# A change to a kernel

A Trainium2 kernel in raw Bass for eight cores. Each change is traced through the code before it is run; then its result is given, and at the end why.

## The inputs

From the reference program:

~~~python
kernel_name = 'mk_prb_d1_jaxref_2048_fada21'
def setup_inputs(seed: int = 0):
    np.random.seed(seed)
    _w = jnp.asarray
    def _L0_attn_setup():
        import jax, jax.numpy as jnp
        import numpy as np
        H = 2048
        I = 4096
        N = 128
        HEADS = 64
        P = 64
        K = 4
        CHUNK = 256
        DT_MIN, DT_MAX = (0.0, 100.0)
        EPS = 1e-05
        def segsum(x):
            T = x.shape[-1]
            cs = jnp.cumsum(x, axis=-1)
            d = cs[..., :, None] - cs[..., None, :]
            mask = jnp.tril(jnp.ones((T, T), dtype=bool))
            return jnp.where(mask, d, -jnp.inf)
        key = jax.random.key(seed)
        ks = jax.random.split(key, 8)
        return {'hidden_states': jax.random.normal(ks[0], (2, 4096, H), jnp.float32), 'in_proj_w': jax.random.normal(ks[1], (2 * (I + N) + HEADS, H), jnp.float32) * 0.02, 'conv_w': jax.random.normal(ks[2], (I + 2 * N, 1, K), jnp.float32) * 0.2, 'conv_b': jax.random.normal(ks[3], (I + 2 * N,), jnp.float32) * 0.02, 'dt_bias': jax.random.uniform(ks[4], (HEADS,), jnp.float32), 'A_log': jnp.log(jax.random.uniform(ks[5], (HEADS,), jnp.float32, 1.0, 16.0)), 'D': jnp.ones((HEADS,), jnp.float32), 'norm_w': jnp.ones((I,), jnp.float32), 'out_proj_w': jax.random.normal(ks[6], (H, I), jnp.float32) * 0.02}
    _L0_attn_in = _L0_attn_setup()
    def _L0_ffn_setup():
        import jax, jax.numpy as jnp
        import numpy as np
        D = 2048
        H_TOTAL = 8192
        E = 8
        K = 2
        HE = H_TOTAL // E
        B, S = (2, 2048)
        key = jax.random.key(seed)
        ks = jax.random.split(key, 8)
        scale_up = 1.0 / np.sqrt(D)
        scale_dn = 1.0 / np.sqrt(HE)
        return {'x': jax.random.normal(ks[0], (B, S, D), dtype=jnp.float32), 'Wg1': jax.random.normal(ks[1], (E, D), dtype=jnp.float32) * 0.02, 'Wg2': jax.random.normal(ks[2], (E, E), dtype=jnp.float32) * 0.2, 'Wup': jax.random.uniform(ks[3], (E, HE, D), dtype=jnp.float32, minval=-scale_up, maxval=scale_up), 'bup': jax.random.uniform(ks[4], (E, HE), dtype=jnp.float32, minval=-scale_up, maxval=scale_up), 'Wdown': jax.random.uniform(ks[5], (E, D, HE), dtype=jnp.float32, minval=-scale_dn, maxval=scale_dn), 'bdown': jax.random.uniform(ks[6], (E, D), dtype=jnp.float32, minval=-scale_dn, maxval=scale_dn)}
    _L0_ffn_in = _L0_ffn_setup()
    _d = {
        "L0_attn_hidden_states": _L0_attn_in["hidden_states"],
        "L0_attn_in_proj_w": _L0_attn_in["in_proj_w"],
        "L0_attn_conv_w": _L0_attn_in["conv_w"],
        "L0_attn_conv_b": _L0_attn_in["conv_b"],
        "L0_attn_dt_bias": _L0_attn_in["dt_bias"],
        "L0_attn_A_log": _L0_attn_in["A_log"],
        "L0_attn_D": _L0_attn_in["D"],
        "L0_attn_norm_w": _L0_attn_in["norm_w"],
        "L0_attn_out_proj_w": _L0_attn_in["out_proj_w"],
        "L0_ffn_Wg1": _L0_ffn_in["Wg1"],
        "L0_ffn_Wg2": _L0_ffn_in["Wg2"],
        "L0_ffn_Wup": _L0_ffn_in["Wup"],
        "L0_ffn_bup": _L0_ffn_in["bup"],
        "L0_ffn_Wdown": _L0_ffn_in["Wdown"],
        "L0_ffn_bdown": _L0_ffn_in["bdown"],
    }
    _x0 = _d["L0_attn_hidden_states"]
    _d["L0_attn_hidden_states"] = jax.random.normal(jax.random.fold_in(jax.random.key(seed), 1), (8, 2048, 2048), dtype=_x0.dtype)
    del _x0
    return _d
~~~

## The kernel

This version passes the check below. Parts that the changes do not touch are left out, as marked.

~~~python
import contextlib
import numpy as np
import concourse.bass as bass
import concourse.mybir as mybir
from concourse.bass_utils import run_bass_kernel_spmd
F32 = mybir.dt.float32
BF16 = mybir.dt.bfloat16
I32 = mybir.dt.int32
AF = mybir.ActivationFunctionType
ALU = mybir.AluOpType
AX = mybir.AxisListType
T = 2048
# ... lines 13 to 19 left out
CH = 128
NCH = T // CH
# ... lines 22 to 29 left out
NBLK = (2 * T + EXP * 127) // 128
# ... lines 31 to 41 left out
class Kernel:
# ... lines 43 to 45 left out
    def sem(self, name):
        return self.stack.enter_context(self.nc.semaphore(name))
# ... lines 48 to 51 left out
    def sb(self, name, shape, dt, scope=None, side=None):
        st = scope if scope is not None else self.stack
        if side is None:
            return st.enter_context(self.nc.sbuf_tensor(name, list(shape), dt))
        return st.enter_context(self.nc.sbuf_tensor(name, list(shape), dt, side=side))
    def build(self):
# ... lines 58 to 77 left out
        self.tril_h = self.din("tril", [128, 128])
        self.bdn_h = self.din("bdn", [EXP, D])
        self.negHE_h = self.din("negHE", [24, 8 * CH])
        self.one3_h = self.din("one3", [3, CH])
# ... lines 82 to 86 left out
        self.csA_h = self.dint("csA", [NCH, 3, NH, CH], BF16)
        self.csB_h = self.dint("csB", [NCH, NH, 3, CH], BF16)
# ... lines 89 to 95 left out
        self.id16 = self.sb("id16", [128, 128], BF16)
        self.tril = self.sb("tril_s", [128, 128], F32)
# ... lines 98 to 109 left out
        self.pall = self.stack.enter_context(nc.psum_tensor("psumAll", [128, 4096], F32))
        self.pb = [self.pall[:, i * 512:(i + 1) * 512] for i in range(8)]
# ... lines 112 to 143 left out
    def scan_inputs(self):
# ... lines 145 to 150 left out
        self.gg = [carve(256, True) for b in range(2)]
        self.w16 = [carve(128) for b in range(2)]
        self.dl = [carve(CH)[0:27] for b in range(4)]
        self.dr = [carve(1024)[0:27] for b in range(3)]
# ... lines 155 to 167 left out
        self.s_x = [self.sem(f"xc_loaded{b}") for b in range(2)]
# ... lines 169 to 175 left out
    def load_cols(self, e, fs):
        b = fs % 2
        e.dma_start(self.ea[b], self.eag_h[0, fs]).then_inc(self.s_cst[b], 16)
        e.dma_start(self.gg[b], self.eag_h[1, fs]).then_inc(self.s_cst[b], 16)
        e.dma_start(self.w16[b], self.w_h[fs]).then_inc(self.s_cst[b], 16)
    def load_dl(self, e, k):
        fs, c = divmod(k, NCH)
        e.dma_start(self.dl[k % 4][0:24, :],
                    self.csB_h[c, fs * 8:fs * 8 + 8].rearrange("h i l -> (h i) l")
                    ).then_inc(self.s_dl[k % 4], 16)
    def load_dr(self, e, k):
        fs, c = divmod(k, NCH)
        e.dma_start(self.dr[k % 3][24:27, :].rearrange("i (h l) -> i h l", h=8),
                    self.csA_h[c, :, fs * 8:fs * 8 + 8, :]).then_inc(self.s_dr[k % 3], 16)
    def load_x(self, e, g):
        fs, cq = divmod(g, 4)
        t0 = (cq % 2) * 512
        e.dma_start(self.xc[g % 2].rearrange("p (j x) -> p j x", j=4),
                    self.xg_h[4 * fs:4 * fs + 4, cq // 2, :, t0:t0 + 512].rearrange(
                        "j p x -> p j x")).then_inc(self.s_x[g % 2], 16)
    def load_z(self, e, k):
        fs, c = divmod(k, NCH)
        e.dma_start(self.z16[k % 3],
                    self.zs_h[c * CH:(c + 1) * CH, fs * 512:(fs + 1) * 512]
# ... lines 200 to 202 left out
        for y, sem, c in ((ya, self.s_ya[b], t), (yb, self.s_yb[b], NTT + t)):
# ... lines 204 to 208 left out
    def phase1(self):
        nc, pb = self.nc, self.pb
        st = contextlib.ExitStack()
# ... lines 212 to 226 left out
        s_x = [self.sem(f"x_loaded{b}") for b in range(3)]
# ... lines 228 to 249 left out
        def sync(e):
            e.dma_start(xt[0][:, :], self.x_h[0:128, :]).then_inc(s_x[0], 16)
            e.dma_start(wg1v, self.wg1_h.rearrange("p (k e) -> p k e", k=KT)).then_inc(s_c, 16)
            e.dma_start(self.idf[:, :], self.idf_h).then_inc(s_c, 16)
            for t in range(1, 3):
                e.dma_start(xt[t][:, :], self.x_h[t * 128:(t + 1) * 128, :]).then_inc(s_x[t], 16)
# ... lines 256 to 261 left out
            for t in range(NTT):
                if t + 3 < NTT:
                    e.wait_ge(s_ap, t + 1)
                    e.dma_start(xt[t % 3][:, :], self.x_h[(t + 3) * 128:(t + 4) * 128, :]
                                ).then_inc(s_x[t % 3], 16)
# ... lines 267 to 277 left out
        def pool(e):
            e.dma_start(self.id16[:, :], self.idf_h).then_inc(s_i16, 16)
# ... lines 280 to 285 left out
        def vector(e):
            def stats(t):
                e.wait_ge(s_x[t % 3], 16 * (t // 3 + 1))
# ... lines 289 to 294 left out
            def nb(t):
                e.wait_ge(s_rs, t + 1)
                e.scalar_tensor_tensor(lnst[:, t * 8 + 4:t * 8 + 5], lnst[:, t * 8:t * 8 + 1],
                                       -1.0, lnst[:, t * 8 + 3:t * 8 + 4],
                                       ALU.mult, ALU.mult).then_inc(s_nb, 1)
# ... lines 300 to 309 left out
            def sub_lo(t):
# ... lines 311 to 314 left out
                e.tensor_tensor(lo[b][:, :], xnf[b][:, :], hi[b][:, :],
                                ALU.subtract).then_inc(s_lo, 1)
# ... lines 317 to 331 left out
            e.tensor_tensor(wsmv[:, :, 72:80], wg1v, wsmv[:, :, 64:72],
                            ALU.subtract).then_inc(s_prep, 1)
# ... lines 334 to 385 left out
        def tensor(e):
            def transposes(t, src, bank, s_in, s_ev, s_out):
                e.wait_ge(s_in, t + 1)
                for j in range(2):
# ... lines 390 to 392 left out
                    for k in range(8):
                        c = 8 * j + k
                        m = e.transpose(pv[:, k * 128:(k + 1) * 128],
                                        src[:, c * 128:(c + 1) * 128], self.id16[:, :])
# ... lines 397 to 441 left out
    def phase2(self):
        nc, pb, pall = self.nc, self.pb, self.pall
        st = contextlib.ExitStack()
# ... lines 445 to 534 left out
        def bc(x, n):
            return x.unsqueeze(2).broadcast_to([128, x.shape[1], n])
        def bm(x, n):
            return x.unsqueeze(1).broadcast_to([128, n, x.shape[1]])
# ... lines 539 to 590 left out
        def conv_bank(n, b2):
            return (0, 2, 5)[conv_set(n)] + b2
        def half_psum(n):
            c0 = conv_bank(n, 0) * 512
            return pall[:, c0:c0 + 1024]
        def sync(e):
# ... lines 597 to 601 left out
            e.dma_start(self.tril[:, :], self.tril_h).then_inc(s_k, 16)
# ... lines 603 to 658 left out
        def pool(e):
# ... lines 660 to 676 left out
            for n in range(1, NHALF):
# ... lines 678 to 690 left out
                if n == 40:
                    e.wait_ge(s_sp, 16 * 24)
                    e.wait_ge(s_gw, 32)
                    for b in range(4):
                        e.dma_start(self.dl[b][24:27, :], self.one3_h).then_inc(self.s_one, 16)
                    for b in range(3):
                        e.dma_start(self.dr[b][0:24, :], self.negHE_h).then_inc(self.s_neg, 16)
# ... lines 698 to 712 left out
        def tensor(e):
            def transposes(n):
# ... lines 715 to 720 left out
                for t in range(8):
                    m = e.transpose(pv[:, t * 128:(t + 1) * 128], src[:, t * 128:(t + 1) * 128],
                                    self.id16[:, :])
# ... lines 724 to 733 left out
            def small(name):
# ... lines 735 to 751 left out
                elif name in ("cs0", "cs1"):
                    e.wait_ge(s_r, r(0, "lm"))
                    m = colsum(self.tril[:, :], int(name[2]))
# ... lines 755 to 766 left out
            def rows_t(n):
# ... lines 768 to 771 left out
                for k in range(8):
                    c = 8 * j + k
                    m = e.transpose(pv[:, k * 128:(k + 1) * 128],
                                    xg[b % 2][:, c * 128:(c + 1) * 128], self.id16[:, :])
                m.then_inc(s_t, 1)
            def hid_t(b):
# ... lines 778 to 780 left out
                for k in range(8):
                    m = e.transpose(pv[:, k * 128:(k + 1) * 128],
                                    h16[b % 2][:, k * 128:(k + 1) * 128], self.id16[:, :])
                m.then_inc(s_h, 1)
            def up(u):
# ... lines 786 to 792 left out
                e.matmul(bank[:, :], self.eqT[:, b:b + 1].broadcast_to([16, 128]),
# ... lines 794 to 804 left out
            for n in range(NHALF):
# ... lines 806 to 810 left out
                for b2 in range(2):
                    t0 = hf * HT + b2 * 512
                    for k in range(KT):
                        m = e.matmul(pb[conv_bank(n, b2)][:, :],
# ... lines 815 to 817 left out
                    if b2 == 0:
# ... lines 819 to 925 left out
        def vector(e):
# ... lines 927 to 929 left out
            def conv(n):
# ... lines 931 to 935 left out
                for kk in (2, 1, 0):
# ... lines 937 to 939 left out
                    if hf == 1:
                        e.wait_ge(s_hl, 4 * j + s)
                        e.scalar_tensor_tensor(
                            cb[:, 0:s], hl[:, 3 - s:3], convw[:, j * 4 + kk:j * 4 + kk + 1],
                            cb[:, 0:s], ALU.mult, ALU.add).then_inc(s_hl, 1)
                    if hf == 1 and kk == 0:
                        e.wait_ge(s_hl, 4 * j + 4)
                    e.scalar_tensor_tensor(
                        cb[:, s:HT], ps[:, 0:HT - s], convw[:, j * 4 + kk:j * 4 + kk + 1],
                        cb[:, s:HT], ALU.mult, ALU.add).then_inc(s_cd, 1)
            def split(name, b):
# ... lines 951 to 956 left out
                e.tensor_tensor(rr[:, 0:512], pb[7][:, :], o[:, 0], ALU.subtract
# ... lines 958 to 961 left out
                e.tensor_tensor(rr[:, 512:1024], rr[:, 0:512], o[:, 1], ALU.subtract
# ... lines 963 to 970 left out
            def top_two():
# ... lines 972 to 978 left out
                e.tensor_tensor(v, ge, cst[:, C_DESC:C_DESC + 128], ALU.mult).then_inc(s_r, 1)
# ... lines 980 to 984 left out
                e.scalar_tensor_tensor(L2, oh1, -1e30, L, ALU.mult, ALU.add).then_inc(s_r, 1)
# ... lines 986 to 990 left out
                e.tensor_tensor(v, ge, cst[:, C_DESC:C_DESC + 128], ALU.mult).then_inc(s_r, 1)
# ... lines 992 to 997 left out
                e.tensor_tensor(dif, m1, m2, ALU.subtract).then_inc(s_r, 1)
            def slot_numbers():
# ... lines 1000 to 1003 left out
                e.tensor_tensor_scan(incl, cst[:, C_KEEP:C_KEEP + 128], totE, 0.0,
                                     ALU.mult, ALU.add).then_inc(s_r, 1)
                w("incl")
                e.tensor_tensor(excl, incl, totE, ALU.subtract).then_inc(s_r, 1)
# ... lines 1008 to 1012 left out
                e.tensor_tensor_scan(binc, cst[:, C_ONE:C_ONE + 8], nb, 0.0,
                                     ALU.mult, ALU.add).then_inc(s_r, 1)
                w("binc")
                e.tensor_tensor(base, binc, nb, ALU.subtract).then_inc(s_r, 1)
                w("base")
                e.scalar_tensor_tensor(et(sbase), bc(base, 16), 128.0, et(excl),
                                       ALU.mult, ALU.add).then_inc(s_r, 1)
# ... lines 1020 to 1024 left out
                e.tensor_tensor(q1, slots, oh1, ALU.mult).then_inc(s_r, 1)
                w("q1")
                e.tensor_reduce(slf[:, 0:16], te(q1), AX.X, ALU.add).then_inc(s_r, 1)
                e.tensor_tensor(q2, slots, oh2, ALU.mult).then_inc(s_r, 1)
# ... lines 1029 to 1032 left out
            def block_keys():
                e.wait_ge(s_ra, ra(0, "th"))
                e.tensor_scalar(self.wts[:, 0:16], th, 0.5, 0.5, ALU.mult, ALU.add
                                ).then_inc(s_r, 1)
                e.tensor_scalar(self.wts[:, 16:32], th, -0.5, 0.5, ALU.mult, ALU.add
                                ).then_inc(s_r, 1)
                w("w2")
                e.tensor_tensor(te(sco), te(oh1), bc(self.wts[:, 0:16], 8), ALU.mult
                                ).then_inc(s_r, 1)
                e.tensor_tensor(te(q1), te(oh2), bc(self.wts[:, 16:32], 8), ALU.mult
# ... lines 1043 to 1047 left out
                e.tensor_tensor(nee, ne8, cst[:, C_EP1:C_EP1 + 8], ALU.mult).then_inc(s_r, 1)
# ... lines 1049 to 1053 left out
                e.tensor_tensor(p3, c3, bm(nee, NBLK), ALU.mult).then_inc(s_r, 1)
# ... lines 1055 to 1057 left out
                e.tensor_scalar(key, eb1, 1.0, None, ALU.subtract).then_inc(s_r, 1)
# ... lines 1059 to 1063 left out
                e.tensor_scalar(nchg, chg, -FAR, FAR, ALU.mult, ALU.add).then_inc(s_r, 1)
                w("nchg")
                e.scalar_tensor_tensor(ix, key, 128.0, nchg, ALU.mult, ALU.add).then_inc(s_r, 1)
# ... lines 1067 to 1069 left out
            def slot_blocks():
                bio = cst[:, C_BIO:C_BIO + NBLK + 1]
                e.tensor_scalar(sdiv, slf, 1.0 / 128, None, ALU.mult).then_inc(s_r, 1)
# ... lines 1073 to 1076 left out
                e.tensor_tensor(oh39, ge40[:, :, 0:NBLK], ge40[:, :, 1:NBLK + 1], ALU.subtract
# ... lines 1078 to 1080 left out
                e.scalar_tensor_tensor(pos, blk1, -128.0, slf, ALU.mult, ALU.add
                                       ).then_inc(s_r, 1)
                e.tensor_scalar(vals[:, :, 0:NBLK], oh39, cst[:, C_PIX:C_PIX + 1], None,
                                ALU.mult).then_inc(s_r, 1)
                for i in range(2):
                    e.tensor_tensor(vals[:, 16 * i:16 * i + 16, NBLK:2 * NBLK],
                                    oh39[:, 16 * i:16 * i + 16, :],
                                    bc(cst[:, C_T16:C_T16 + 16], NBLK), ALU.mult
# ... lines 1089 to 1103 left out
            def expert_bias():
# ... lines 1105 to 1110 left out
                e.scalar_tensor_tensor(self.bup[:, :], buph, cst[0:16, C_LOM:C_LOM + 1], bupf,
                                       ALU.mult, ALU.add).then_inc(s_r, 1)
            def step_sizes():
# ... lines 1114 to 1118 left out
                e.scalar_tensor_tensor(heads(aa), heads(dt), -1.0, bm(eA, NCH),
                                       ALU.mult, ALU.mult).then_inc(s_r, 1)
# ... lines 1121 to 1128 left out
            def gate_u(u):
# ... lines 1130 to 1133 left out
                e.scalar_tensor_tensor(h16[b % 2][:, h * 512:(h + 1) * 512], ut[h], 1.0,
                                       pb[5 + h][:, :], ALU.add, ALU.mult).then_inc(s_uh, 1)
            e.wait_ge(s_k, 128)
            logits_in()
            for n in range(NHALF):
# ... lines 1139 to 1148 left out
                if n == 4:
                    block_keys()
                if n == 5:
                    slot_blocks()
                if n == 6:
                    slot_places()
                    expert_bias()
                if n == small_at["tk"]:
                    slot_tokens()
                    step_sizes()
                if n == small_at["cs0"]:
                    copy_sum("cs0", csS[:, 0:512])
                if n == small_at["cl0"]:
                    copy_sum("cl0", clS[:, 0:512])
                if n == small_at["cs1"]:
                    copy_sum("cs1", csS[:, 512:1024])
                if n == small_at["cl1"]:
                    copy_sum("cl1", clS[:, 512:1024])
                    w("cl1c")
                    e.tensor_tensor(dsx, clS, csS, ALU.subtract).then_inc(s_r, 1)
                if n == 18:
                    e.wait_ge(s_ra, ra(0, "ds"))
                    e.tensor_tensor(by_group(w16s), from_heads(dt), from_heads(dsx), ALU.mult
                                    ).then_inc(s_r, 1)
                    e.tensor_tensor(csm, csS, lnd, ALU.subtract).then_inc(s_r, 1)
                for i, name in enumerate(("A0", "A1", "B0", "B1")):
                    if n == small_at[name]:
                        split(name, i)
        with nc.Block() as block:
            block.tensor(tensor)
            block.vector(vector)
            block.scalar(scalar)
            block.gpsimd(pool)
            block.sync(sync)
        st.close()
    def phase3(self):
        nc, pb, pall = self.nc, self.pb, self.pall
        st = contextlib.ExitStack()
        btok = self.btok
        ea, gg, w16, dl, dr, xc = self.ea, self.gg, self.w16, self.dl, self.dr, self.xc
        hd, z16, zt, y, sq = self.hd, self.z16, self.zt, self.y, self.sq
        s_dl, s_dr, s_x, s_zl, s_hd = self.s_dl, self.s_dr, self.s_x, self.s_zl, self.s_hd
        wz = [self.late, self.sb("wzs1", [128, KT * 512], BF16, st)]
# ... lines 1192 to 1198 stand in the diff
        ygs = [self.sb(f"ygs{b}", [128, 512], BF16, st) for b in range(3)]
        Mt = [self.sb(f"Mt{b}", [128, 1024], BF16, st) for b in range(3)]
        Xd = [self.sb(f"Xd{b}", [128, 512], BF16, st) for b in range(2)]
        yg = [self.sb(f"yg{b}", [128, 512], BF16, st) for b in range(2)]
# ... lines 1203 to 1209 stand in the diff
        s_zt = self.sem("z_tanh")
        s_zs = self.sem("z_gated")
        s_yo = self.sem("yoff_matmul")
        s_st = self.sem("state_matmul")
        s_yd = self.sem("ydiag_matmul")
        s_yt = self.sem("yg_transposed")
        s_e1 = self.sem("yoff_scaled")
        s_xd = self.sem("Xd_done")
        s_df = self.sem("skip_factors")
        s_xD = self.sem("XD_done")
        s_pg = self.sem("state_decayed")
        s_pa = self.sem("state_added")
        s_p16 = self.sem("state_cast")
        s_y = self.sem("y_done")
        s_yg = self.sem("y_gated")
        s_sq = self.sem("y_squared")
        s_nwh = self.sem("nw_halved")
        s_ye = self.sem("ygT_evicted")
        s_ygst = [self.sem(f"ygT_stored{b}") for b in range(3)]
        s_dn = self.sem("down_matmul")
        s_de = self.sem("down_evicted")
        s_ys = [self.sem(f"rows_stored{b}") for b in range(4)]
        NI = 8 * NCH
        NDU = 4 * NBLK
        NZ0 = 2 * NCH
        D0, D1, DQ = 4, 112, 45
        def downs(k):
            if k < D0 or k >= D1:
                return range(0)
            if k < NZ0:
                w = NZ0 - D0
                return range(DQ * (k - D0) // w, DQ * (k - D0 + 1) // w)
            w = D1 - NZ0
            return range(DQ + (NDU - DQ) * (k - NZ0) // w,
                         DQ + (NDU - DQ) * (k - NZ0 + 1) // w)
        def first_downs(k):
            dn = list(downs(k))
            return dn[:(len(dn) + 1) // 2], dn[(len(dn) + 1) // 2:]
        def n_state(k):
            return (k // NCH) * (NCH - 1) + k % NCH
        def n_off(k):
            return (k // NCH) * (NCH - 1) + k % NCH - 1
        def n_decay(k):
            return (k // NCH) * (NCH - 2) + k % NCH - 1
        def hq(x, k):
            fs, c = divmod(k, NCH)
            return x[fs % 2][:, c * 8:c * 8 + 8].unsqueeze(2).broadcast_to([128, 8, PP])
        def hq4(x, k):
            fs, c = divmod(k, NCH)
            return x[fs % 2][:, c * 8:c * 8 + 8].rearrange("p (j h) -> p j h", j=4).unsqueeze(
                3).broadcast_to([128, 4, 2, PP])
        def bth(x):
            return x.rearrange("p (h q) -> p h q", h=8)
        def x_item(k):
            return xc[(k // 4) % 2].rearrange("p (j t c) -> p j t c", j=4, t=4)[:, :, k % 4, :]
        LATE = 7 * NCH + 5
        ring = []
        for k in range(NI):
            d1, d2 = first_downs(k)
            ring += [("d", n) for n in d1 + d2]
            if k >= 1:
                ring.append(("t", k - 1))
        ring.append(("t", NI - 1))
        place = {job: i for i, job in enumerate(ring)}
        def ring_bank(job):
            return pb[6 + place[job] % 2]
        def ring_free(e, job):
            i = place[job]
            if i >= 2:
                kind, n = ring[i - 2]
                if kind == "d":
                    e.wait_ge(s_de, n + 1)
                else:
                    e.wait_ge(s_ye, 4 * (n + 1))
        def sync(e):
            def store_y(k):
                fs, c = divmod(k, NCH)
                e.wait_ge(s_ye, 4 * (k + 1))
                e.dma_start(self.ygt_h[c, :, fs * 512:(fs + 1) * 512], ygs[k % 3][:, :]
                            ).then_inc(s_ygst[k % 3], 16)
            def store_rows(n):
                b, u = divmod(n, 4)
                e.wait_ge(s_de, n + 1)
                e.dma_start(self.ys_h[b * 128:(b + 1) * 128, u * 512:(u + 1) * 512],
                            yst[n % 4][:, :]).then_inc(s_ys[n % 4], 16)
            for b in range(2):
                e.wait_ge(self.s_xst[b], 16 * 32)
            for k in range(NI):
                fs, c = divmod(k, NCH)
                if k % 4 == 0 and k + 4 < NI:
                    if k >= 4:
                        e.wait_ge(s_yd, k)
                    self.load_x(e, k // 4 + 1)
                if c == 4 and fs < 7:
                    if fs >= 1:
                        e.wait_ge(s_y, fs * NCH)
                    self.load_cols(e, fs + 1)
                if k + 2 < NZ0:
                    if k >= 1:
                        e.wait_ge(s_yg, k)
                    self.load_z(e, k + 2)
                for n in downs(k):
                    if n >= 1:
                        store_rows(n - 1)
# ... lines 1314 to 1319 stand in the diff
                    e.wait_ge(s_zm, 5 * NCH)
# ... lines 1321 to 1327 stand in the diff
                e.wait_ge(s_ygst[b], 16 * len(range(b, NI, 3)))
            for b in range(4):
                e.wait_ge(s_ys[b], 16 * (NDU // 4))
        def pool(e):
            row = e.alloc_register("last_expert_row3")
# ... lines 1333 to 1343 stand in the diff
                        e.wait_ge(s_dn, n)
                        e.indirect_dma_start(
                            self.w_piece(u), None, self.wdn_h[u],
                            bass.IndirectOffsetOnAxis(self.wi[:, b + 1:b + 2], 0),
                            bounds_check=row, oob_is_err=False).then_inc(self.s_wd[u], 16)
                if k % NCH == 0 and 3 <= k // NCH <= 6:
                    fs = k // NCH + 1
                    e.wait_ge(s_zm, NCH * (fs - 3))
                    e.dma_start(wz[fs % 2][:, :], self.wz_h[fs]).then_inc(self.s_wz[fs % 2], 16)
                if 40 <= k < 112 and k % 3 == 0:
                    n = (k - 40) // 3
                    o, q = divmod(n, 8)
                    cols = slice(q * 2048, (q + 1) * 2048)
                    e.dma_start(self.wob_h[o, :, cols], self.wo_h[1 + o, :, cols]
                                ).then_inc(self.s_wob[o], 16)
                if k == LATE:
                    e.wait_ge(s_zm, 5 * NCH)
                    for b in range(4):
                        e.wait_ge(s_ys[b], 16 * (NDU // 4))
                    self.gather_rows(e, slot, 0, self.ya0, self.yb0)
                if k == D1:
                    e.wait_ge(s_dn, NDU)
                    for h in range(2):
                        e.dma_start(self.wbuf[h][:, :], self.wo_h[0, :, h * 8192:(h + 1) * 8192]
                                    ).then_inc(self.s_wo[0], 16)
        def tensor(e):
            def gram(c):
                if c >= 1:
                    e.wait_ge(s_gm, c)
                e.matmul(pb[0][:, 0:128], self.bct[:, c * CH:(c + 1) * CH],
                         self.bct[:, T + c * CH:T + (c + 1) * CH],
                         start=True, stop=True).then_inc(s_g, 1)
            def decay(k):
                e.wait_ge(s_dl[k % 4], 16 * (k // 4 + 1))
                e.wait_ge(s_dr[k % 3], 16 * (k // 3 + 1))
# ... lines 1379 to 1391 stand in the diff
                n = k - NZ0
                e.wait_ge(self.s_wz[fs % 2], 16 * (fs // 2 + 1))
                if n >= 1:
                    e.wait_ge(s_zs, n)
                for j in range(KT):
                    m = e.matmul(pb[0][:, :], self.xnT[:, j, c * CH:(c + 1) * CH],
                                 wz[fs % 2][:, j * 512:(j + 1) * 512],
                                 start=(j == 0), stop=(j == KT - 1))
                m.then_inc(s_zm, 1)
            def yoff(k):
                c = k % NCH
                i = n_off(k)
                e.wait_ge(s_p16, i + 1)
                if i >= 1:
                    e.wait_ge(s_e1, i)
                e.matmul(pb[3][:, :], self.bct[:, T + c * CH:T + (c + 1) * CH],
                         P16[i % 2][:, :], start=True, stop=True).then_inc(s_yo, 1)
            def state(k):
                c = k % NCH
                i = n_state(k)
                e.wait_ge(s_xd, i + 1)
                if i >= 1:
                    e.wait_ge(s_pa, i)
                e.matmul(pb[4][:, :], btok[:, c * 128:(c + 1) * 128], Xd[i % 2][:, :],
                         start=True, stop=True).then_inc(s_st, 1)
            def ydiag(k):
                e.wait_ge(s_m, k + 1)
                e.wait_ge(s_x[(k // 4) % 2], 16 * (k // 8 + 1))
                e.wait_ge(s_xD, k + 1)
                if k >= 1:
                    e.wait_ge(s_y, k)
                e.matmul(pb[5][:, :], self.id16[:, :], XD[k % 2][:, :], start=True, stop=False)
                x = x_item(k)
                for h in range(8):
                    m = e.matmul(pb[5][:, h * PP:(h + 1) * PP],
                                 Mt[k % 3][:, h * CH:(h + 1) * CH],
                                 x[:, h // 2, (h % 2) * PP:(h % 2 + 1) * PP],
                                 start=False, stop=(h == 7))
                m.then_inc(s_yd, 1)
            def down(n):
                b, u = divmod(n, 4)
                e.wait_ge(self.s_wd[u], 16 * (b + 1))
                if u == 0:
                    e.wait_ge(s_hd[b % 2], 16 * (b // 2 + 1))
                ring_free(e, ("d", n))
                bank = ring_bank(("d", n))
                w = self.w_piece(u)
                for j in range(8):
                    m = e.matmul(bank[:, :], hd[b % 2][:, j * 128:(j + 1) * 128],
                                 w[:, j * 512:(j + 1) * 512], start=(j == 0), stop=(j == 7))
                m.then_inc(s_dn, 1)
            def ygt(k):
                e.wait_ge(s_yg, k + 1)
                ring_free(e, ("t", k))
                pv = ring_bank(("t", k))[:, 0:256].bitcast(BF16)
                for j in range(4):
                    m = e.transpose(pv[:, j * 128:(j + 1) * 128],
                                    yg[k % 2][:, j * 128:(j + 1) * 128], self.id16[:, :])
# ... lines 1450 to 1456 stand in the diff
                c = k % NCH
                d1, d2 = first_downs(k)
                if k + 1 < NI:
                    decay(k + 1)
                if k + 1 < NCH:
                    gram(k + 1)
                if c >= 1:
                    yoff(k)
                if c < NCH - 1:
                    state(k)
                for n in d1:
                    down(n)
                ydiag(k)
                if NZ0 <= k + 1 < NI:
                    zgroup(k + 1)
                for n in d2:
                    down(n)
                if k >= 1:
                    ygt(k - 1)
            ygt(NI - 1)
        def scalar(e):
            def tanh_z(k):
                n = k - NZ0
                e.wait_ge(s_zm, n + 1)
                if n >= 2:
                    e.wait_ge(s_zs, n - 1)
                e.activation(zt[n % 2], pb[0][:, :], AF.Tanh, scale=0.5
                             ).then_inc(s_zt, 1)
            def square(k):
                fs, c = divmod(k, NCH)
                e.wait_ge(s_y, k + 1)
                if k >= 1:
                    e.wait_ge(s_sq, k)
# ... lines 1490 to 1496 stand in the diff
            def cast(k):
                i = n_state(k)
                e.wait_ge(s_pa, i + 1)
                if i >= 2:
                    e.wait_ge(s_yo, i - 1)
                e.activation(P16[i % 2][:, :], P32[:, :], AF.Copy).then_inc(s_p16, 1)
            def evict_down(n):
                e.wait_ge(s_dn, n + 1)
                if n >= 4:
                    e.wait_ge(s_ys[n % 4], 16 * (n // 4))
                e.activation(yst[n % 4][:, :], ring_bank(("d", n))[:, :], AF.Copy, scale=0.5
                             ).then_inc(s_de, 1)
            def evict_ygt(k):
                fs = k // NCH
                e.wait_ge(s_yt, k + 1)
                if k == 0:
                    e.wait_ge(s_nwh, 1)
                if k >= 3:
                    e.wait_ge(s_ygst[k % 3], 16 * (k // 3))
                pv = ring_bank(("t", k))[:, 0:256].bitcast(BF16)
                for j in range(4):
                    e.activation(ygs[k % 3][:, j * 128:(j + 1) * 128],
                                 pv[:, j * 128:(j + 1) * 128], AF.Copy,
                                 scale=self.nwcol[:, fs * 4 + j:fs * 4 + j + 1]
                                 ).then_inc(s_ye, 1)
            dexp(0)
            for k in range(NI):
                d1, d2 = first_downs(k)
                if k == 1:
                    for b in range(2):
                        e.wait_ge(self.s_xst[b], 16 * 32)
                if k >= NZ0:
                    tanh_z(k)
                if k + 1 < NI:
                    dexp(k + 1)
                if k + 3 < NI:
                    self.load_dl(e, k + 3)
                    self.load_dr(e, k + 3)
                if k % NCH < NCH - 1:
                    cast(k)
                for n in d1:
                    evict_down(n)
                square(k)
                for n in d2:
                    evict_down(n)
                if k >= 1:
                    evict_ygt(k - 1)
            evict_ygt(NI - 1)
        def vector(e):
            def skip_factors(fs):
                if fs == 0:
                    e.wait_ge(self.s_dc, 16)
                if fs >= 2:
                    e.wait_ge(s_xD, NCH * (fs - 1))
# ... lines 1551 to 1565 stand in the diff
                                ALU.mult).then_inc(s_gm, 1)
            def mask(k):
                c = k % NCH
                mt = Mt[k % 3][:, :].rearrange("p (h l) -> p h l", h=8)
                e.wait_ge(s_ex, k + 1)
                e.wait_ge(s_gm, min(k, NCH - 1) + 1)
                e.tensor_tensor(mt, mt, Gm[:, c * CH:(c + 1) * CH].unsqueeze(1)
                                .broadcast_to([128, 8, CH]), ALU.mult).then_inc(s_m, 1)
            def xdec(k):
                i = n_state(k)
                e.wait_ge(s_x[(k // 4) % 2], 16 * (k // 8 + 1))
                e.wait_ge(self.s_cst[(k // NCH) % 2], 48 * (k // (2 * NCH) + 1))
                if i >= 2:
                    e.wait_ge(s_st, i - 1)
                e.tensor_tensor(Xd[i % 2][:, :].rearrange("p (j h q) -> p j h q", j=4, h=2),
                                x_item(k).rearrange("p j (h q) -> p j h q", h=2),
                                hq4(w16, k), ALU.mult).then_inc(s_xd, 1)
            def gate_z(k):
                n = k - NZ0
                e.wait_ge(s_zt, n + 1)
                e.wait_ge(s_yg, k - 2)
                e.scalar_tensor_tensor(z16[k % 3], zt[n % 2], 1.0, pb[0][:, :],
                                       ALU.add, ALU.mult).then_inc(s_zs, 1)
            def scale_off(k):
                i = n_off(k)
                e.wait_ge(s_yo, i + 1)
                if k >= 2:
                    e.wait_ge(s_sq, k - 1)
# ... lines 1594 to 1603 stand in the diff
                if k % NCH >= 1:
                    e.wait_ge(s_pg, n_decay(k) + 1)
                    e.tensor_tensor(P32[:, :], P32[:, :], pb[4][:, :], ALU.add
                                    ).then_inc(s_pa, 1)
                else:
                    if i >= 1:
                        e.wait_ge(s_p16, i)
                    e.tensor_copy(P32[:, :], pb[4][:, :]).then_inc(s_pa, 1)
            def add_y(k):
                yb = y[k % 2]
                e.wait_ge(s_yd, k + 1)
                if k % NCH >= 1:
                    e.wait_ge(s_e1, n_off(k) + 1)
                    e.tensor_tensor(yb, yb, pb[5][:, :], ALU.add).then_inc(s_y, 1)
                else:
                    if k >= 2:
                        e.wait_ge(s_sq, k - 1)
                        e.wait_ge(s_yg, k - 1)
                    e.tensor_copy(yb, pb[5][:, :]).then_inc(s_y, 1)
            def gate_y(k):
                e.wait_ge(s_y, k + 1)
                if k >= NZ0:
                    e.wait_ge(s_zs, k - NZ0 + 1)
                else:
                    e.wait_ge(s_zl[k % 3], 16 * (k // 3 + 1))
                if k >= 2:
# ... lines 1630 to 1651 stand in the diff
                    gram_mask(k + 1)
                if c < NCH - 1:
                    add_state(k)
                if k + 1 < NI and (k + 1) % NCH < NCH - 1:
                    xdec(k + 1)
                add_y(k)
# ... lines 1658 to 1665 stand in the diff
            block.tensor(tensor)
            block.vector(vector)
            block.scalar(scalar)
            block.gpsimd(pool)
            block.sync(sync)
        st.close()
    def phase4(self):
        nc, pb = self.nc, self.pb
        st = contextlib.ExitStack()
        wo = [None] + [self.sb(f"wo{s}", [128, 32 * 512], BF16, st) for s in range(1, 4)]
        ygc = [self.ygc0, self.sb("ygc1", [128, I4], BF16, st)[:, :], self.bct[:, :]]
        acc = [self.sb(f"acc{b}", [128, D], F32, st) for b in range(3)]
        ya = [self.ya0, self.sb("ya1", [128, D], BF16, st)[:, :]]
        yb = [self.yb0, self.sb("yb1", [128, D], BF16, st)[:, :]]
        scoT = self.btok[0:EXP, :]
        bdn16 = self.sb("bdn16", [EXP, D], BF16, st)
        rst = self.sb("rst", [128, NTT], F32, st)
        s_sc = self.sem("scoT_loaded")
        s_bd = self.sem("bdn_loaded")
        s_rs = self.sem("rms_sum")
        s_ra = self.sem("rms_act")
        s_yg, s_ya, s_yb = self.s_ygc, self.s_ya, self.s_yb
        s_x = [self.sem(f"xres_loaded{b}") for b in range(3)]
        s_bm = self.sem("bias_matmul")
        s_be = self.sem("bias_added")
        s_ad = self.sem("rows_added")
        s_om = self.sem("out_matmul")
        s_of = self.sem("out_final")
        s_ost = [self.sem(f"out_stored{b}") for b in range(3)]
        order = [(t, s) for s in range(4) for t in range(3)]
        order += [(t, s) for t in range(3, NTT) for s in range(4)]
        def wo_block(s, j):
            if s == 0:
                return self.wbuf[j // 16][:, (j % 16) * 512:(j % 16 + 1) * 512]
            return wo[s][:, j * 512:(j + 1) * 512]
        place = {ts: n for n, ts in enumerate(order)}
        def sync(e):
            def load(t):
                e.wait_ge(s_om, place[(t - 3, 3)] + 1)
                e.dma_start(ygc[t % 3], self.ygt_h[t]).then_inc(s_yg[t % 3], 16)
                e.wait_ge(s_ost[t % 3], 16 * (t // 3))
                e.dma_start(acc[t % 3][:, :], self.x_h[t * 128:(t + 1) * 128, :]
                            ).then_inc(s_x[t % 3], 16)
            e.dma_start(ygc[1], self.ygt_h[1]).then_inc(s_yg[1], 16)
            e.dma_start(scoT.rearrange("e (t c) -> e t c", t=NTT),
                        self.scoh_h.rearrange("(t e) c -> e t c", t=NTT)).then_inc(s_sc, 16)
            e.dma_start(acc[0][:, :], self.x_h[0:128, :]).then_inc(s_x[0], 16)
            e.dma_start(ygc[2], self.ygt_h[2]).then_inc(s_yg[2], 16)
            for t in range(1, 3):
                e.dma_start(acc[t][:, :], self.x_h[t * 128:(t + 1) * 128, :]
                            ).then_inc(s_x[t], 16)
# ... lines 1717 to 1743 left out
        def vector(e):
            def prep(t):
                b = t % 2
                ab = acc[t % 3]
                e.wait_ge(s_x[t % 3], 16 * (t // 3 + 1))
# ... lines 1749 to 1755 left out
                e.scalar_tensor_tensor(ab[:, :], ya[b], self.wts[:, t:t + 1], ab[:, :],
                                       ALU.mult, ALU.add).then_inc(s_ad, 1)
                e.wait_ge(s_yb[b], 16 * (t // 2 + 1))
                e.wait_ge(s_ad, 2 * t + 1)
                e.scalar_tensor_tensor(ab[:, :], yb[b], self.wts[:, NTT + t:NTT + t + 1],
                                       ab[:, :], ALU.mult, ALU.add).then_inc(s_ad, 1)
            def final(n):
# ... lines 1763 to 1766 left out
                e.scalar_tensor_tensor(acc[t % 3][:, sl], pb[n % 4][:, :], rst[:, t:t + 1],
                                       acc[t % 3][:, sl], ALU.mult, ALU.add).then_inc(s_of, 1)
# ... lines 1769 to 1818 left out
def shared_weights(inputs):
# ... lines 1820 to 1863 left out
    w["one3"] = np.ones((3, CH), f32)
    w["idf"] = np.eye(128, dtype=f32)
    w["tril"] = np.triu(np.ones((128, 128), f32))
# ... lines 1867 to 1887 left out
~~~

## The check

Each version is built for the chip and then run in the instruction-level simulator with its race detector on. The run must end, and the outputs must be finite and agree with the reference within bounds. A version can fail by a data race, a semaphore race, a deadlock, NaN or inf, wrong values, a read of memory that it has not written, or a refusal by the build. The simulator fills memory that was never written with NaN and refuses most reads of bytes that still belong to an earlier tile. The race detector takes semaphore waits and drains, with what follows from them, as order. Queue order serves between TensorE's matmuls and transposes, except in the row-tile case below; on another engine it does not order a compute instruction's write after an earlier compute instruction's read, whatever the distance. It also counts as data races, when nothing orders them, two engines on one PSUM bank and 32-partition quadrant, reads included; two matmuls from different row tiles of one tiling mode into one bank and quadrant; and two Pool instructions in which different Q7 cores both read or both write the same 16 partitions, the cores being counted from each operand's start partition. A wait on an engine's compute instruction covers its earlier compute instructions. Most reads of SBUF or PSUM bytes last written under another tensor's name are refused, padding included.

## Change 1, to the kernel above

~~~diff
--- before.py
+++ after.py
@@ -1192,7 +1192,6 @@
         dfx = [self.sb(f"dfx{b}", [128, 512], BF16, st) for b in range(2)]
         P32 = self.sb("P32", [128, 512], F32, st)
         P16 = [self.sb(f"P16_{b}", [128, 512], BF16, st) for b in range(2)]
-        neg = self.sb("neg", [128, CH], BF16, st)
         Gm = self.sb("Gm", [128, NCH * CH], BF16, st)
         XD = [self.sb(f"XD{b}", [128, 512], BF16, st) for b in range(2)]
         yst = [self.sb(f"yst{b}", [128, 512], BF16, st) for b in range(4)]
@@ -1203,7 +1202,7 @@
         s_g = self.sem("g_matmul")
         s_gm = self.sem("g_masked")
         s_dm = self.sem("decay_matmul")
-        s_ng = self.sem("neg_mask")
+        s_cl = self.sem("decay_clamped")
         s_ex = self.sem("decay_exp")
         s_m = self.sem("decay_masked")
         s_zm = self.sem("z_matmul")
@@ -1314,6 +1313,8 @@
                     if n % 4 == 0 and n >= 4 and n // 4 + 1 < NBLK:
                         e.wait_ge(s_dn, n)
                         self.load_h(e, n // 4 + 1)
+                if k == D1:
+                    store_rows(NDU - 1)
                 if k >= 2:
                     store_y(k - 2)
                 if k == LATE:
@@ -1321,7 +1322,6 @@
                     for b in range(3):
                         e.wait_ge(s_ygst[b], 16 * len(range(b, 7 * NCH + 1, 3)))
                     e.dma_start(self.ygc0, self.ygt_h[0]).then_inc(self.s_ygc[0], 16)
-            store_rows(NDU - 1)
             store_y(NI - 2)
             store_y(NI - 1)
             for b in range(3):
@@ -1333,11 +1333,29 @@
             e.reg_mov(row, EXP * 128 - 1)
             slot = e.alloc_register("last_slot3")
             e.reg_mov(slot, NBLK * 128 - 1)
+            def skip_x(k):
+                fs = k // NCH
+                e.wait_ge(s_x[(k // 4) % 2], 16 * (k // 8 + 1))
+                e.wait_ge(s_df, fs + 1)
+                if k >= 2:
+                    e.wait_ge(s_yd, k - 1)
+                e.tensor_tensor(XD[k % 2][:, :].rearrange("p (j c) -> p j c", j=4), x_item(k),
+                                dfx[fs % 2][:, :].rearrange("p (j c) -> p j c", j=4), ALU.mult
+                                ).then_inc(s_xD, 1)
+            def decay_state(k):
+                e.wait_ge(s_p16, n_state(k))
+                e.tensor_tensor(bth(P32[:, :]), bth(P32[:, :]), hq(gg, k), ALU.mult
+                                ).then_inc(s_pg, 1)
             for b in range(2):
                 e.wait_ge(self.s_xst[b], 16 * 32)
             for fs in (2, 3):
                 e.dma_start(wz[fs % 2][:, :], self.wz_h[fs]).then_inc(self.s_wz[fs % 2], 16)
+            skip_x(0)
             for k in range(NI):
+                if 1 <= k % NCH < NCH - 1:
+                    decay_state(k)
+                if k + 1 < NI:
+                    skip_x(k + 1)
                 for n in downs(k):
                     b, u = divmod(n - 1, 4)
                     if n >= 1 and b + 1 < NBLK:
@@ -1379,13 +1397,8 @@
                 if k >= 1:
                     e.wait_ge(s_ex, k)
                 for b2 in range(2):
-                    e.matmul(pb[1 + b2][:, :], dl[k % 4][:, :],
-                             dr[k % 3][:, b2 * 512:(b2 + 1) * 512], start=True, stop=False)
-                for b2 in range(2):
-                    m = e.matmul(pb[1 + b2][:, :].rearrange("p (h l) -> p h l", h=4),
-                                 self.id16[:, :],
-                                 neg[:, :].unsqueeze(1).broadcast_to([128, 4, CH]),
-                                 start=False, stop=True)
+                    m = e.matmul(pb[1 + b2][:, :], dl[k % 4][:, :],
+                                 dr[k % 3][:, b2 * 512:(b2 + 1) * 512], start=True, stop=True)
                 m.then_inc(s_dm, 1)
             def zgroup(k):
                 fs, c = divmod(k, NCH)
@@ -1450,7 +1463,6 @@
                 m.then_inc(s_yt, 1)
             e.wait_ge(self.s_one, 64)
             e.wait_ge(self.s_neg, 48)
-            e.wait_ge(s_ng, 1)
             gram(0)
             decay(0)
             for k in range(NI):
@@ -1490,7 +1502,7 @@
                 e.activation(sq, y[k % 2], AF.Square,
                              accum_out=self.ss[:, c * 8 + fs:c * 8 + fs + 1]).then_inc(s_sq, 1)
             def dexp(k):
-                e.wait_ge(s_dm, k + 1)
+                e.wait_ge(s_cl, k + 1)
                 if k >= 3:
                     e.wait_ge(s_yd, k - 2)
                 e.activation(Mt[k % 3][:, :], pall[:, 512:1536], AF.Exp).then_inc(s_ex, 1)
@@ -1551,15 +1563,10 @@
                 e.tensor_copy(bth(dfx[fs % 2][:, :]),
                               self.dcol[:, fs * 8:fs * 8 + 8].unsqueeze(2).broadcast_to(
                                   [128, 8, PP])).then_inc(s_df, 1)
-            def skip_x(k):
-                fs = k // NCH
-                e.wait_ge(s_x[(k // 4) % 2], 16 * (k // 8 + 1))
-                e.wait_ge(s_df, fs + 1)
-                if k >= 2:
-                    e.wait_ge(s_yd, k - 1)
-                e.tensor_tensor(XD[k % 2][:, :].rearrange("p (j c) -> p j c", j=4), x_item(k),
-                                dfx[fs % 2][:, :].rearrange("p (j c) -> p j c", j=4), ALU.mult
-                                ).then_inc(s_xD, 1)
+            def clamp(k):
+                e.wait_ge(s_dm, k + 1)
+                e.tensor_scalar(pall[:, 512:1536], pall[:, 512:1536], 4.7, None, ALU.min
+                                ).then_inc(s_cl, 1)
             def gram_mask(c):
                 e.wait_ge(s_g, c + 1)
                 e.tensor_tensor(Gm[:, c * CH:(c + 1) * CH], pb[0][:, 0:128], self.tril[:, :],
@@ -1594,10 +1601,6 @@
                     e.wait_ge(s_yg, k - 1)
                 e.tensor_tensor(bth(y[k % 2]), bth(pb[3][:, :]), hq(ea, k), ALU.mult
                                 ).then_inc(s_e1, 1)
-            def decay_state(k):
-                e.wait_ge(s_p16, n_state(k))
-                e.tensor_tensor(bth(P32[:, :]), bth(P32[:, :]), hq(gg, k), ALU.mult
-                                ).then_inc(s_pg, 1)
             def add_state(k):
                 i = n_state(k)
                 e.wait_ge(s_st, i + 1)
@@ -1630,22 +1633,20 @@
                     e.wait_ge(s_yt, k - 1)
                 e.tensor_tensor(yg[k % 2][:, :], y[k % 2], z16[k % 3], ALU.mult
                                 ).then_inc(s_yg, 1)
-            e.tensor_scalar(neg[:, :], self.tril[:, :], 1.0, 1e30, ALU.subtract, ALU.mult
-                            ).then_inc(s_ng, 1)
+            clamp(0)
             gram_mask(0)
             xdec(0)
             skip_factors(0)
-            skip_x(0)
             mask(0)
             e.wait_ge(self.s_nw, 16)
             e.tensor_scalar(self.nwcol[:, 8:32], self.nwcol[:, 8:32], 0.5, None, ALU.mult
                             ).then_inc(s_nwh, 1)
             for k in range(NI):
                 c = k % NCH
+                if k + 1 < NI:
+                    clamp(k + 1)
                 if k >= NZ0:
                     gate_z(k)
-                if 1 <= c < NCH - 1:
-                    decay_state(k)
                 if c >= 1:
                     scale_off(k)
                 if k + 1 < NCH:
@@ -1658,8 +1659,6 @@
                 gate_y(k)
                 if c == NCH - 2 and k + 2 < NI:
                     skip_factors(k // NCH + 1)
-                if k + 1 < NI:
-                    skip_x(k + 1)
                 if k + 1 < NI:
                     mask(k + 1)
         with nc.Block() as block:
~~~

### Trace

1. Hunks in order.
- Tile `neg` [128,128] BF16 goes.
- `s_ng` becomes `s_cl`.
- `store_rows(NDU - 1)` moves from after the sync loop to `k == D1`.
- `skip_x` and `decay_state` move from Vector to Pool, touching XD, dfx, xc, P32, gg, `s_xD`, `s_pg`.
- `decay` keeps one matmul per bank (1 and 2), with `stop=True`.
- The PE wait on `s_ng` goes.
- `dexp` waits on `s_cl` instead of `s_dm`.
- Vector gains `clamp` on `pall[:, 512:1536]`, and loses the `neg` write and the two moved helpers.

2. Values without the mask. Could an unmasked exponent be cut, or a masked one overflow? Stored entries carry cs differences plus ln dt (`csm` is `csS - lnd`). On the kept triangle the cs part is at most 0, so the exponent is at most ln dt. The inputs state DT_MAX = 100, and ln 100 = 4.605, below 4.7, so no kept entry changes. A masked entry becomes at most exp(4.7), about 110, which is finite. `mask` multiplies it by Gm, and `gram_mask` multiplies the gram by `self.tril`, which is zero there. 110 times 0 is 0. Large negative exponents still give 0. `tril` comes from `np.triu`, diagonal included, and Gm already used it.

3. Banks 1 and 2. Writers and readers are now decay (PE), clamp (Vector, in place) and dexp (Scalar). Trip 0: decay(0) increments `s_dm` to 1; `e.wait_ge(s_dm, k + 1)` admits clamp(0), `s_cl` 1; dexp(0) waits 1, then `s_ex` 1. decay(1) has `e.wait_ge(s_ex, k)`, value 1. Trip 60: decay(60) waits `s_ex` 60, which dexp(59) gives after clamp(59). Trip 127 is the same with 127. The three never meet in a bank; no other engine touches columns 512 to 1535 in the printed code. Each matmul has start and writes the whole 512 columns, so no old has_written bit matters: the Trainium skill's PSUM page says a first_mm matmul clears the bank's bits and overwrites. Clamp has one PSUM tensor input and a 4-byte output, which the same page allows for VectorE.

4. Can Vector now block, since clamp(k+1) opens iteration k? It needs decay(k+1), first in PE iteration k, so PE iteration k-1 must end. That iteration needs ydiag(k-1): mask(k-1), made in Vector iteration k-2, and skip_x(k-1), made in Pool iteration k-2. zgroup(k) waits `s_zs` for gate_z(k-1), Vector iteration k-1. ygt(k-2) waits gate_y(k-2). Down ring waits reach evictions in Scalar iteration k-1 at latest, which follow cast(k-1) and square(k-1), both fed by Vector iteration k-1. decay(k+1) itself needs dexp(k), issued in Scalar iteration k-1, after clamp(k) of Vector iteration k-1. None needs Vector iteration k. At k=0: clamp(1) needs dexp(0), which needs clamp(0); gram_mask(1) follows gram(1), issued after decay(1). No cycle.

5. Pool `skip_x`. Trip 0: waits `s_x[0]` 16 and `s_df` 1, from skip_factors(0), which sits after clamp(0), gram_mask(0) and xdec(0), none of which needs Pool. Trip k: `e.wait_ge(s_yd, k - 1)` covers ydiag(k-2), the last reader of XD[k%2]. ydiag waits `s_xD` k+1. Trip 16, Pool iteration 15: needs `s_df` 2, given by skip_factors(1) at Vector k=14. Does Vector overwrite dfx while Pool reads? `e.wait_ge(s_xD, NCH * (fs - 1))` stands for fs at least 2: for fs=2 it demands 16, all uses of dfx[0] in group 0. Does load_x overwrite xc under Pool? At k=8 it waits `s_yd` 8, and ydiag(7) waited `s_xD` 8, so every read of items 4 to 7 and before is covered.

6. Pool `decay_state`. P32: add_state(k-1) on Vector, then cast(k-1) on Scalar, then Pool. `e.wait_ge(s_p16, n_state(k))`: k=1 waits 1, which is cast(0), itself after `s_pa` 1. `s_pg` becomes 1 and add_state(1) waits n_decay(1)+1 = 1. k=17: n_state 16, which is cast(16); n_decay 14, so 15 is waited; c=1..14 gave 14 before it. That agrees. At c=0 the copy waits `s_p16` i. The old Vector wait on `s_p16` is thus replaced through `s_pg`.

7. Does Pool know gg is loaded? It has no `s_cst` wait. The chain is xdec(16fs), which waits `s_cst` at 48 per group for all three loads; `s_xd`; state matmul; add_state(16fs); cast(16fs); then decay_state(16fs+1). It is closed by the `s_p16` wait. Overwrite of gg: load_cols(fs+1) waits `s_y` fs*NCH. For fs=1 that is 16, add_y(15), after add_state(14) on Vector, which waited `s_pg` 14. Closed.

8. Pool operand rules. XD, xc, dfx, P32 and gg are all SBUF, 128 partitions, tensor_tensor only; no PSUM operand. Each core meets its own partitions in every operand, and repeated writes of P32 or XD are parted by the semaphore chains above.

9. Can Pool's DMA waits starve the compute it now carries? In iteration k decay_state(k) and skip_x(k+1) come first. Then `e.wait_ge(s_dn, n)` for n in downs(k) wants down(n-1), at most PE iteration k, whose ydiag(k) uses skip_x(k). The wz wait at k=48 is `s_zm` 16, zgroup(47), PE iteration 46. At k=112 `s_dn` 156 wants down(155), iteration 111.

10. LATE = 117: Pool waits `s_ys[b]` for 16*39 each, with NBLK 39 and NDU 156. The last store, row 155 on `s_ys[3]`, would come after the sync loop if unmoved and hang Pool, as sync needs ydiag up to 127. It is now at k=112, where `s_de` 156 follows from evictions in Scalar iteration 111. Sync's other waits at 112 reach only `s_yd` 112 and `s_ye` for earlier items. No hang.

11. The gather can now land near k=117 rather than after the loop. Which bytes do ya0 and yb0 use? Their carving is left out; ygc0 plus both is 8192+4096+4096 = 16384 bytes, equal to `late` (16*512*2). The size match suggests, but does not prove, an alias with wz[0]. That buffer's last use is fs=6, k=96..111, and `s_zm` 80 is exactly zgroup(111). The ygc0 load at the same k uses the same wait. Nothing printed contradicts it.

12. Vector waits lost with skip_x: `s_yd` k, `s_x` and `s_df`, which Vector itself increments. xdec waits `s_x` itself, add_y waits `s_yd` itself, and scale_off's y hazards keep `s_sq` and `s_yg`. dexp still waits `s_yd` k-2 before reusing Mt. No remaining use of `neg` or `s_ng` is printed.

13. Weighing: no fault was found. The riskiest new access is Pool's in-place update of P32 with gg, closed by `e.wait_ge(s_p16, n_state(k))` and add_state's `s_pg` wait. The residual doubt lies in the unseen carving of ya0 and yb0. The forecast is a pass.

Verdict before the run: it passes the check (chance of passing: 90 in 100).

### Result

The version passed the check. It also gave the right result on a Trainium2 chip.

## Why change 1 passed

A near version deadlocked:

~~~text
DeadlockException: Deadlock detected!
simulate(): machine quiescent with 5 timeline(s) still parked — deadlock:
  Core 0: ACT waits for DVE, DVE waits for PL, PL waits for SP, SP waits for ACT.
  Core 0: ACT is stuck at I-24531 (EventSemaphore, just before kernel.py:1513): state_added (Sem224) is 111 and must be >= 112. DVE I-21592 (TensorTensor, kernel.py:1608) would add 1, but comes 1 instruction after I-21591, where DVE is stuck; 8 more instructions would add to it.
[cut]
~~~

From that version to this one:

~~~diff
--- before.py
+++ after.py
@@ -1314,4 +1314,6 @@
                         e.wait_ge(s_dn, n)
                         self.load_h(e, n // 4 + 1)
+                if k == D1:
+                    store_rows(NDU - 1)
                 if k >= 2:
                     store_y(k - 2)
@@ -1321,5 +1323,4 @@
                         e.wait_ge(s_ygst[b], 16 * len(range(b, 7 * NCH + 1, 3)))
                     e.dma_start(self.ygc0, self.ygt_h[0]).then_inc(self.s_ygc[0], 16)
-            store_rows(NDU - 1)
             store_y(NI - 2)
             store_y(NI - 1)
~~~

The riskiest part is that Pool, which in the passing kernel only issued DMAs in phase 3, now also makes `s_xD` and `s_pg` through `skip_x` and `decay_state`. At `k == LATE` (117) Pool waits `e.wait_ge(s_ys[b], 16 * (NDU // 4))`. NBLK is 39 and NDU is 156, so each semaphore must reach 16 * 39. Row 155 is the 39th store on `s_ys[3]`. Before, its store after the sync loop only held back later Pool DMAs.

The near version kept that store after the loop. Its message has ACT wanting `state_added` 112, which is cast(118), since `n_state(118)` is 111. DVE waits for Pool one instruction before the add of add_state(118), so for `s_pg` from decay_state(118). `state_added` at 111 shows that add_state(117), and so decay_state(117), is done. The message has Pool waiting for SP. The `s_x` wait of skip_x(118) was already met for xdec(118), so the only wait on SP left before decay_state(118) is the LATE wait on `s_ys`. SP waits for ACT: `evict_ygt(116)` precedes cast(118), so SP is at `store_y(117)`, whose `evict_ygt(117)` comes after cast(118). So the store on which Pool waits never issues.

`if k == D1: store_rows(NDU - 1)` issues it at 112. It needs only `s_de` 156, from evictions in Scalar iteration 111, so Pool's wait ends. The deciding rule comes from the code: a queue that feeds others must not wait for a store issued behind work that needs that queue's later compute.

The trace in hindsight. Step 10 decided it: the moved store on `s_ys[3]` and the hang of the unmoved one, which the near run confirms. One phrase there is false: "sync needs ydiag up to 127". The loop's last `store_y` is item 125, whose eviction is in Scalar iteration 126 behind square(126), so the highest item needed is ydiag(126). Step 4 overstates one link: a ring wait that reaches Scalar iteration k-1 is for an eviction of `d1`, which follows cast(k-1) but comes before square(k-1); its conclusion stands. Step 11 rested on left-out carving of `ya0` and `yb0`. The pass settles that doubt for the simulator, and the chip gave the right result. The clamp, the one-matmul `decay` and the Pool handoffs held too.

To carry over. When compute moves onto a queue that only issued DMAs, recheck each wait already on that queue: whatever it waits for must be issued without needing the queue's later compute.
